# A change to a kernel

A Trainium2 kernel in Tile. Each change is traced through the code before it is run; then its result is given, and at the end why.

## The inputs

The reference program's inputs, by name, type and shape:

~~~text
L0_attn_x: float32 [16, 512, 128]
L0_attn_qkv_w: float32 [384, 128]
L0_attn_qkv_b: float32 [384]
L0_attn_proj_w: float32 [128, 128]
L0_attn_proj_b: float32 [128]
L0_ffn_router_w: float32 [160, 128]
L0_ffn_expert_bias: float32 [160]
L0_ffn_w_gate: float32 [160, 64, 128]
L0_ffn_w_down: float32 [160, 128, 64]
L0_ffn_w_gate_shared: float32 [64, 128]
L0_ffn_w_down_shared: float32 [128, 64]
L0_c: float32 [16, 128]
L0_wmod: float32 [128, 768]
~~~

## The kernel

This version passes the check below.

~~~python
from contextlib import ExitStack
from collections import deque
from types import SimpleNamespace
import concourse.bass as bass
import concourse.tile as tile
from concourse import mybir
from concourse._compat import with_exitstack
FP = mybir.dt.float32
BF = mybir.dt.bfloat16
I32 = mybir.dt.int32
AF = mybir.ActivationFunctionType
ALU = mybir.AluOpType
AX = mybir.AxisListType
PSUM = bass.MemoryType.PSUM
SA, CA, GA, SB, CB, GB = range(6)
NB = 16
S = 512
D = 128
P = 128
NBLK = S // P
H = 16
HD = 8
HP = 32
GH = P // HP
NG = H // GH
NREP = 4
MROW = 96
VW = 168
E = 160
I = 64
NC = E * I // P
GROUPS = (4, 4, 4, 3, 1)
TOPK = 8
FAR = 1e30
LAG = 3
PACE, PACE_SLOTS = 1.3, 0.75
AFTER, LATER, AHEAD, SLACK = 0.8, 3.0, 3.0, 3.0
URGENT = 3
EPS = 1e-5
TOPK_EPS = 1e-9
ROUTED = 2.5
SCALE = HD ** -0.5
def slot_blocks(batches):
    return TOPK * NBLK * batches + NC
NKM = slot_blocks(max(GROUPS))
def spare(batches):
    return 8 if batches > 1 else 6
def heads_of(v):
    return v[:, :, 0 : H * (HD + 1)].rearrange("p n (h e) -> p n h e", e=HD + 1)
@with_exitstack
def block_kernel(ctx: ExitStack, tc: tile.TileContext, t: dict, out: bass.AP):
    nc = tc.nc
    PE, SP = mybir.EngineType.PE, mybir.EngineType.SP
    ctx.enter_context(
        tc.manual_schedule(engines={PE, SP, mybir.EngineType.Activation, mybir.EngineType.DVE})
    )
    const = ctx.enter_context(tc.tile_pool(name="const", bufs=1))
    sb = ctx.enter_context(tc.tile_pool(name="sb", bufs=1))
    now = SimpleNamespace(ps=None, pairs=3)
    steps = Steps()
    vec, act = Counted(nc.vector, steps, "vec"), Counted(nc.scalar, steps, "act")
    def load(name, shape, dt=FP, rows=False, pool=const):
        dst = pool.tile(shape, dt, tag=name, name=name)
        nc.sync.dma_start(out=dst, in_=t[name].partition_broadcast(P) if rows else t[name])
        return dst
    def mm(out_, lhsT, rhs, start=True, stop=True, share=1):
        steps.last = nc.tensor.matmul(out_, lhsT=lhsT, rhs=rhs, start=start, stop=stop).ins
        n = 1
        for d in rhs.shape[1:]:
            n *= d
        steps.work(max(n, 64) * (4 if rhs.dtype == FP else 1) / share / 2400)
    def turned(out_, in_, ident):
        steps.last = nc.tensor.transpose(out_, in_, ident).ins
        steps.work(0.11 if in_.dtype == FP else 0.06)
    xs = {}
    def fetch_x(b):
        xs[b] = sb.tile([P, NBLK, D], FP, tag="x", name="x", bufs=5)
        nc.sync.dma_start(out=xs[b], in_=t["x"][b].rearrange("(n p) d -> p n d", p=P))
    fetch_x(0)
    with tc.tile_pool(name="pmod", bufs=1, space=PSUM) as pp, tc.tile_pool(
        name="smod", bufs=1
    ) as sp:
        mod = modulation(nc, t, const, pp, sp)
        wproj = load("wprojT", [D, D])
        bv, bproj = load("bv", [D, 1], pool=sp), load("bproj", [D, 1], pool=sp)
        bias_e = load("bias_e", [1, E], pool=sp)
        gated = const.tile([D, NB], FP, tag="gated", name="gated")
        pb_ = pp.tile([D, 1], FP)
        mm(pb_, wproj, bv)
        nc.vector.tensor_tensor(bproj, pb_, bproj, ALU.add)
        nc.vector.tensor_scalar(gated, mod[:, GA, :], bproj, None, ALU.mult)
        bias3 = const.tile([3, E], BF, tag="bias3", name="bias3")
        three_ = sp.tile([1, 3, E], BF)
        nc.vector.tensor_copy(three_[:, 0, :], bias_e)
        nc.vector.tensor_tensor(bias_e, bias_e, three_[:, 0, :], ALU.subtract)
        nc.vector.tensor_copy(three_[:, 1, :], bias_e)
        nc.vector.tensor_tensor(three_[:, 2, :], bias_e, three_[:, 1, :], ALU.subtract)
        for i in range(3):
            nc.sync.dma_start(out=bias3[i : i + 1, :], in_=three_[:, i, :])
    attn = ExitStack()
    sa = attn.enter_context(tc.tile_pool(name="attn", bufs=1))
    now.ps = attn.enter_context(tc.tile_pool(name="attn_ps", bufs=1, space=PSUM))
    c = SimpleNamespace(
        ident=load("ident", [P, P]),
        wqk=load("wqk", [D, 2, 2, D], pool=sa),
        bqk=load("bqk", [D, 2, 2], pool=sa),
        turn=load("turn", [D, 2, S], pool=sa),
        wv=load("wvT", [D, D], pool=sa),
        identb=load("identb", [P, P], BF),
        mask_q=load("mask_q", [P, 2, P], BF, pool=sa),
        mask_k=load("mask_k", [P, 2, P], BF, pool=sa),
        wproj=wproj,
        onesb=load("onesb", [P, P], BF),
    )
    def load_rest():
        c.wrout = load("wroutT", [D, E])
        c.wgs = load("wgsT", [D, I])
        c.wds = load("wdsT", [I, D])
        c.ones = load("ones", [P, 1])
        c.earlier = load("earlier", [P, P], BF)
        c.high = load("high", [P, E])
        c.half = load("half", [2, P], BF)
        c.many = load("many", [1, P], BF)
        c.pairs = load("pairs", [NC, 2, NC])
        c.spread = load("spread", [NC, 2, E])
        c.table = load("table", [P, 2, NKM])
    eps = const.tile([P, 1], FP, tag="eps", name="eps")
    nc.vector.memset(eps, EPS)
    minus = const.tile([P, 1], FP, tag="minus", name="minus")
    nc.vector.memset(minus, -1.0)
    zeros = const.tile([P, 2, D], FP, tag="zeros", name="zeros")
    nc.vector.memset(zeros, 0.0)
    def bank2():
        return now.ps.tile([P, 2, S], FP, tag="s", name="s", bufs=now.pairs)
    def bank(shape=None, dt=FP):
        return now.ps.tile(shape or [P, S], dt, tag="o", name="o", bufs=1)
    stat = const.tile([P, 2, NB * NBLK, 2], FP, tag="stat", name="stat")
    def moments(kind, b, blocks):
        for j in blocks:
            six = sb.tile([P, 6], FP, tag="six", name="six", bufs=2)
            vec.bn_stats(six, xs[b][:, j, :])
            vec.bn_aggr(stat[:, kind, b * NBLK + j, :], six)
    def invert(kind, b):
        s = stat[:, kind, b * NBLK : (b + 1) * NBLK, 1]
        act.activation(s, s, AF.Ln, bias=eps)
        act.activation(s, s, AF.Exp, scale=-0.5)
    def offsets(kind, b):
        m = stat[:, kind, b * NBLK : (b + 1) * NBLK, 0]
        s = stat[:, kind, b * NBLK : (b + 1) * NBLK, 1]
        vec.scalar_tensor_tensor(m, m, -1.0, s, ALU.mult, ALU.mult)
    def normalize(y, kind, b):
        for j in range(NBLK):
            n = b * NBLK + j
            act.activation(
                y[:, j, :],
                xs[b][:, j, :],
                AF.Identity,
                bias=stat[:, kind, n, 0:1],
                scale=stat[:, kind, n, 1:2],
            )
    NO_SYNC = mybir.DependencyInfo(mybir.DependencyClass.NoSync, mybir.DependencyReason.DATA)
    SYNC = mybir.DependencyInfo(mybir.DependencyClass.Sync, mybir.DependencyReason.DATA)
    behind = []
    def in_order(ins):
        if behind:
            tc.add_manual_dep(ins, behind[-1].name, NO_SYNC, reason="order of issue")
        behind.append(ins)
    def paced(ins):
        if steps.last is not None:
            tc.add_manual_dep(ins, steps.last.name, SYNC, reason="pace")
        in_order(ins)
    def side(op, *args):
        in_order(getattr(nc.gpsimd, op)(*args).ins)
        return LATER
    reps = []
    for i in range(NREP):
        pair = [
            sa.tile([P, GH, S], BF, tag=f"{side_}rep{i}", name=f"{side_}rep{i}") for side_ in "qk"
        ]
        for rep in pair:
            (in_order(nc.gpsimd.memset(rep, 0.0).ins) if i else nc.vector.memset(rep, 0.0))
        ones_ = pair[1][MROW : MROW + 3]
        (in_order(nc.gpsimd.memset(ones_, 1.0).ins) if i else nc.vector.memset(ones_, 1.0))
        reps.append(pair)
    vs = [sa.tile([P, NBLK, VW], FP, tag=f"v{i}", name=f"v{i}") for i in range(3)]
    for v in vs:
        in_order(nc.gpsimd.memset(v, 0.0).ins)
        in_order(nc.gpsimd.memset(heads_of(v)[:, :, :, HD : HD + 1], 1.0).ins)
    parts = [tc.dram_tile([2, NG, 3 * HD, GH * S], BF, name=f"parts{i}") for i in range(3)]
    done = {}
    def prepare(b):
        for j in range(0, NBLK, 2):
            moments(0, b, (j, j + 1))
            yield
        invert(0, b)
        yield
        offsets(0, b)
        yield
        xn = sa.tile([P, NBLK, D], FP, tag="xn", name="xn")
        normalize(xn, 0, b)
        yield
        pt = bank2()[:, 0, :]
        for j in range(NBLK):
            turned(pt[:, j * P : (j + 1) * P], xn[:, j, :], c.ident)
        hT = sa.tile([D, S], FP, tag="hT", name="hT")
        act.activation(
            hT, pt, AF.Identity, bias=mod[:, SA, b : b + 1], scale=mod[:, CA, b : b + 1]
        )
        for work in (rotate(b, 0, hT), rotate(b, 1, hT), values(b, hT)):
            steps.add(3, work, AFTER)
        yield
    def rotate(b, side_, hT):
        pq = bank2()
        rot = sa.tile([P, 2, S], FP, tag="rot", name="rot", bufs=2)
        for n in range(2):
            mm(pq[:, n, :], c.wqk[:, n, side_, :], hT)
        for n in range(2):
            vec.scalar_tensor_tensor(
                rot[:, n, :],
                pq[:, n, :],
                c.bqk[:, n, side_ : side_ + 1],
                c.turn[:, n, :],
                ALU.add,
                ALU.mult,
            )
        yield
        r = rot[:, 0, :]
        vec.tensor_tensor(r, r, rot[:, 1, :], ALU.add)
        three = sa.tile([P, 3, S], BF, tag="three", name="three", bufs=2)
        act.copy(three[:, 0, :], r)
        yield
        yield side("tensor_tensor", r, r, three[:, 0, :], ALU.subtract)
        act.copy(three[:, 1, :], r)
        yield
        yield side("tensor_tensor", three[:, 2, :], r, three[:, 1, :], ALU.subtract)
        to = parts[b % 3]
        for i in range(3):
            if side_ == 0:
                out_ = to[0].rearrange("g (d i) t -> (g d) i t", i=3)[:, i, :]
            else:
                out_ = to[1][:, HD * i : HD * (i + 1), :]
            nc.sync.dma_start(out=out_, in_=three[:, i, :])
        done[b] = done.get(b, 0) + 1
    def values(b, hT):
        pv = bank2()[:, 0, :].rearrange("p (j d) -> p j d", d=D)
        for j in range(NBLK):
            mm(pv[:, j, :], hT[:, j * P : (j + 1) * P], c.wv)
        act.copy(
            heads_of(vs[b % 3])[:, :, :, 0:HD], pv.rearrange("p j (h d) -> p j h d", d=HD)
        )
        done[b] = done.get(b, 0) + 1
        yield
    def fetch(gg):
        b, g = divmod(gg, NG)
        q, k = (rep[0 : 9 * HD].rearrange("r h t -> r (h t)") for rep in reps[gg % NREP])
        of = parts[b % 3]
        nc.sync.dma_start(out=k, in_=of[1, g].unsqueeze(1).broadcast_to([3 * HD, 3, GH * S]))
        for j in range(3):
            nc.sync.dma_start(out=q[3 * HD * j : 3 * HD * (j + 1)], in_=of[0, g])
    def scores(gg, heads, spans, keys):
        q, k = reps[gg % NREP]
        s = bank2().rearrange("p a t -> p (a t)").rearrange("p (h t) -> p h t", h=len(heads))
        n_bank = len(heads) // 2
        for a, h in enumerate(heads):
            for m, (i, c0) in enumerate(spans):
                first = m == 0 and a % n_bank == 0
                blk = slice(i * P, (i + 1) * P)
                if keys:
                    mm(s[:, a, c0 : c0 + S - P * i], k[:, h, blk], q[:, h, i * P : S], first, False)
                else:
                    n = P * (i + 1)
                    mm(
                        s[:, a, c0 : c0 + n], q[0:MROW, h, blk], k[0:MROW, h, 0:n], first, False
                    )
        mask = c.mask_k if keys else c.mask_q
        for a in range(2):
            if len(heads) == 4:
                c0 = 0 if keys else P
                mm(s[:, 2 * a : 2 * a + 2, c0 : c0 + P], c.identb, mask, False, True)
            elif len(spans) == 2:
                c0 = 0 if keys else 2 * P
                to = s[:, a, c0 : c0 + 2 * P].rearrange("p (n t) -> p n t", n=2)
                mm(to, c.identb, mask, False, True)
            else:
                c0 = 0 if keys else S - P
                mm(s[:, a, c0 : c0 + P], c.identb, mask[:, 0, :], False, True)
        return s
    mins = {}
    def maxima(gg, heads, spans):
        if gg not in mins:
            mins[gg] = sa.tile([P, NBLK, GH], FP, tag="mins", name="mins", bufs=3)
        s = scores(gg, heads, spans, False)
        for i, c0 in spans:
            vec.tensor_reduce(
                mins[gg][:, i, heads.start : heads.stop],
                s[:, :, c0 : c0 + P * (i + 1)],
                AX.X,
                ALU.max,
                negate=True,
            )
    MAXIMA = (
        (range(0, 2), ((3, 0),)),
        (range(2, 4), ((3, 0),)),
        (range(0, 2), ((2, 0), (0, 3 * P))),
        (range(2, 4), ((2, 0), (0, 3 * P))),
        (range(0, 4), ((1, 0),)),
    )
    def shift(gg):
        m = mins.pop(gg)
        ms = sa.tile([P, NBLK, 3, GH], BF, tag="ms", name="ms", bufs=2)
        vec.tensor_copy(ms[:, :, 0, :], m)
        vec.tensor_tensor(m, m, ms[:, :, 0, :], ALU.subtract)
        vec.tensor_copy(ms[:, :, 1, :], m)
        vec.tensor_tensor(ms[:, :, 2, :], m, ms[:, :, 1, :], ALU.subtract)
        yield "o"
        pm = bank([3 * GH, S], BF)
        for j in range(NBLK):
            turned(pm[:, j * P : (j + 1) * P], ms[:, j].rearrange("p i h -> p (i h)"), c.identb)
        mT = sa.tile([3 * GH, S], BF, tag="mT", name="mT", bufs=2)
        act.copy(mT, pm)
        nc.sync.dma_start(out=reps[gg % NREP][0][MROW : MROW + 3], in_=mT)
        shifted.add(gg)
    shifted = set()
    WEIGHTS = {0: (0, 0), 3: (1, 0), 1: (1, P), 2: (2, 0)}
    EXPS = (
        (range(0, 2), ((0, 0),)),
        (range(2, 4), ((0, 0),)),
        (range(0, 2), ((3, 0), (1, P))),
        (range(2, 4), ((3, 0), (1, P))),
        (range(0, 4), ((2, 0),)),
    )
    pts = [
        sa.tile([P, GH, n], FP, tag=f"pT{i}", name=f"pT{i}") for i, n in enumerate((S, S, 2 * P))
    ]
    def exponentials(gg, heads, spans):
        s = scores(gg, heads, spans, True)
        pT = pts[WEIGHTS[spans[0][0]][0]]
        act.activation(pT[:, heads.start : heads.stop, :], s, AF.Exp, scale=SCALE)
    def weighted(gg, i, av):
        b, g = divmod(gg, NG)
        which, c0 = WEIGHTS[i]
        for r in range(GH):
            at = (GH * g + r) * (HD + 1)
            mm(
                av[HP * r : HP * (r + 1), i * P : S],
                vs[b % 3][:, i, at : at + HP],
                pts[which][:, r, c0 : c0 + S - P * i],
                i == 0,
                i == 2,
                share=GH,
            )
    def collect(g, avs, att):
        pt = bank()
        for j in range(NBLK):
            turned(pt[:, j * P : (j + 1) * P], avs[:, j * P : (j + 1) * P], c.ident)
        wide_ = pt.rearrange("p (j h d) -> p j h d", j=NBLK, d=HP)
        rs = sb.tile([P, NBLK, GH], FP, tag="rs", name="rs")
        vec.reciprocal(rs, wide_[:, :, :, HD])
        n = HD * GH
        vec.tensor_tensor(
            att[:, :, g * n : (g + 1) * n].rearrange("p j (h d) -> p j h d", d=HD),
            wide_[:, :, :, 0:HD],
            rs.unsqueeze(3).broadcast_to([P, NBLK, GH, HD]),
            ALU.mult,
        )
    def project(b, att):
        pt = bank2()[:, 0, :]
        for j in range(NBLK):
            turned(pt[:, j * P : (j + 1) * P], att[:, j, :], c.ident)
        aT = sb.tile([D, S], FP, tag="gT", name="aT")
        act.copy(aT, pt)
        yield
        py = bank2()[:, 0, :]
        mm(py, c.wproj, aT)
        yT = sb.tile([D, S], FP, tag="gT", name="yT")
        act.activation(
            yT, py, AF.Identity, bias=gated[:, b : b + 1], scale=mod[:, GA, b : b + 1]
        )
        yield
        pt = bank2()[:, 0, :]
        for j in range(NBLK):
            turned(pt[:, j * P : (j + 1) * P], yT[:, j * P : (j + 1) * P], c.ident)
        vec.tensor_tensor(xs[b], xs[b], pt.rearrange("p (j d) -> p j d", d=D), ALU.add)
        nc.sync.dma_start(out=rest[b], in_=xs[b])
    rest = [tc.dram_tile([P, NBLK, D], FP, name=f"rest{b}") for b in range(NB)]
    rows = [tc.dram_tile([P, NBLK, D], FP, name=f"rows{b}") for b in range(NB)]
    keys = [tc.dram_tile([P, NBLK, E], FP, name=f"keys{b}") for b in range(NB)]
    chosen = [tc.dram_tile([P, NBLK, E], BF, name=f"chosen{b}") for b in range(NB)]
    somes = const.tile([1, len(GROUPS)], I32, tag="somes", name="somes")
    class Group:
        def __init__(self, g):
            self.g, self.size, self.first = g, GROUPS[g], sum(GROUPS[:g])
            self.tb = NBLK * self.size
            self.nk = slot_blocks(self.size)
            self.nq = self.nk // 4
            self.idx = sb.tile([P, self.tb, TOPK], I32, tag=f"idx{g}", name="idx")
            self.pid = sb.tile([1, self.nq, 9], I32, tag=f"pid{g}", name="pid")
            self.some = somes[:, g : g + 1]
            self.m, self.before = [], []
            self.hide = tc.dram_tile([2, self.nk * P], BF, name=f"hide{g}")
            self.xg = tc.dram_tile([self.nk * P, D], FP, name=f"xg{g}")
            self.yg = tc.dram_tile([self.nk * P, D], FP, name=f"yg{g}")
        def clear(self, k):
            to = self.xg
            if k < 0:
                to, k = self.yg[4 * P * (self.nq - spare(self.size)) :, :], -4 - k
            view = to.rearrange("(p n) d -> p n d", p=P)[:, k : k + 4, :]
            nc.sync.dma_start(
                out=view.rearrange("p (a n) d -> p a n d", a=2),
                in_=zeros.unsqueeze(1).broadcast_to([P, 2, 2, D]),
            )
    def route(gr, i):
        b = gr.first + i
        for j in range(0, NBLK, 2):
            moments(1, b, (j, j + 1))
            yield
        invert(1, b)
        pr = bank2()[:, 0, 0 : 2 * D].rearrange("p (n d) -> p n d", d=D)
        for n, kind in enumerate((SB, CB)):
            mm(pr[:, n, :], mod[:, kind, b : b + 1].broadcast_to([D, P]), c.ident)
        row = sb.tile([P, 2, D], FP, tag="row", name="row")
        act.copy(row, pr)
        yield
        offsets(1, b)
        yield
        h = sb.tile([P, NBLK, D], FP, tag="h", name="h")
        normalize(h, 1, b)
        xs.pop(b)
        yield
        full = [P, NBLK, D]
        side("tensor_tensor", h, h, row[:, 1:2, :].broadcast_to(full), ALU.mult)
        yield side("tensor_tensor", h, h, row[:, 0:1, :].broadcast_to(full), ALU.add) + 1.5
        nc.sync.dma_start(out=rows[b], in_=h)
        pt = bank2()[:, 0, :]
        for j in range(NBLK):
            turned(pt[:, j * P : (j + 1) * P], h[:, j, :], c.ident)
        hT = sb.tile([D, S], FP, tag="hT2", name="hT2")
        act.copy(hT, pt)
        yield
        pl = bank2()[:, :, 0 : 2 * E]
        for j in range(NBLK):
            to = pl[:, j // 2, j % 2 * E : (j % 2 + 1) * E]
            mm(to, hT[:, j * P : (j + 1) * P], c.wrout, j % 2 == 0, False)
            mm(to, c.onesb[0:3, :], bias3, False, j % 2 == 1)
        key = sb.tile([P, NBLK, E], FP, tag="prob", name="prob")
        act.activation(
            key.rearrange("p (a j) e -> p a (j e)", a=2), pl, AF.Exp, scale=-1.0
        )
        act.activation(key, key, AF.Identity, bias=minus, scale=-1.0)
        yield
        nc.sync.dma_start(out=keys[b], in_=key)
        top = sb.tile([P, NBLK, TOPK], FP, tag="top", name="top")
        marked = sb.tile([P, NBLK, E], FP, tag="marked", name="marked")
        for j in range(NBLK):
            vec.max(top[:, j, :], key[:, j, :])
            vec.match_replace(
                out=marked[:, j, :],
                in_to_replace=top[:, j, :],
                in_values=key[:, j, :],
                imm_value=1.0,
            )
            if j % 2:
                yield
        m = sb.tile([P, NBLK, E], BF, tag="m", name="m", bufs=max(GROUPS) + 2)
        vec.tensor_scalar(m, marked, 0.0, None, ALU.is_gt)
        nc.sync.dma_start(out=chosen[b], in_=m)
        gr.m.append(m)
        yield
        before = sb.tile([P, E], BF, tag="before", name="before", bufs=max(GROUPS) + 3)
        if i == 0:
            vec.memset(before, 0.0)
            gr.before.append(before)
            before = sb.tile([P, E], BF, tag="before", name="before", bufs=max(GROUPS) + 3)
        two = sb.tile([P, 2, E], BF, tag="two", name="two")
        vec.tensor_tensor(two, m[:, 0:2, :], m[:, 2:4, :], ALU.add)
        vec.tensor_tensor(two[:, 0, :], two[:, 0, :], two[:, 1, :], ALU.add)
        vec.tensor_tensor(before, gr.before[-1], two[:, 0, :], ALU.add)
        gr.before.append(before)
    def place(gr):
        tmp = lambda shape, dt, tag: sb.tile(shape, dt, tag=tag, name=tag)
        nk = gr.nk
        pc = bank2()[:NC, 0, 0:2]
        for a in range(2):
            mm(
                pc[:, a : a + 1],
                gr.before[-1].rearrange("p (k a) -> p a k", a=2)[:, a, :],
                c.onesb[:, 0:1],
            )
        num = tmp([NC, 6], FP, "num")
        whole = tmp([NC, 1], I32, "whole")
        vec.tensor_copy(num[:, 0:1], pc[:, 0:1])
        vec.tensor_tensor(num[:, 1:2], num[:, 0:1], pc[:, 1:2], ALU.add)
        vec.tensor_scalar(whole, num[:, 1:2], float(P - 1), None, ALU.add)
        vec.tensor_scalar(whole, whole, 7, None, ALU.arith_shift_right)
        vec.tensor_scalar(num[:, 2:3], whole, 1.0, None, ALU.max)
        blocks, slots = c.table[:, 0, :nk], c.table[:, 1, :nk]
        yield
        pe = bank2()[:NC, 0, 0:2]
        for a in range(2):
            mm(pe[:, a : a + 1], c.pairs[:, a, :], num[:, 2:3])
        edge = tmp([NC, 2], FP, "edge")
        vec.tensor_copy(edge, pe)
        vec.tensor_scalar(num[:, 3:4], edge[:, 0:1], float(P), None, ALU.mult)
        vec.tensor_tensor(num[:, 4:5], num[:, 0:1], num[:, 3:4], ALU.add)
        vec.tensor_tensor(num[:, 5:6], num[:, 1:2], num[:, 3:4], ALU.add)
        yield
        pb = bank2()[0:1, 0, 0:E]
        for n, col in enumerate((3, 0)):
            mm(pb, num[:, col : col + 1], c.spread[:, n, :], n == 0, n == 1)
        first = tmp([1, 2, E], I32, "first")
        digits = tmp([1, 2, E], BF, "digits")
        vec.tensor_scalar(first[:, 0, :], pb, 1.0, None, ALU.add)
        vec.tensor_scalar(first[:, 1, :], first[:, 0, :], 255, None, ALU.bitwise_and)
        vec.tensor_scalar(first[:, 0, :], first[:, 0, :], 8, None, ALU.logical_shift_right)
        vec.tensor_copy(digits, first)
        yield
        pair = tmp([NC, 2, NKM], FP, "of")
        ended, of = pair[:, 0, :nk], pair[:, 1, :nk]
        vec.tensor_scalar(ended, blocks[:NC, :], edge[:, 1:2], None, ALU.is_ge)
        vec.tensor_scalar(of, blocks[:NC, :], edge[:, 0:1], None, ALU.is_ge)
        vec.tensor_tensor(of, of, ended, ALU.subtract)
        yield
        pp_ = bank2()[0:1, 0, 0:nk]
        mm(pp_, c.ones[:NC, :], ended)
        pid = gr.pid[:, : gr.nq, :]
        four = pp_.rearrange("o (q j) -> o q j", j=4)
        n0 = nk - 4 * spare(gr.size)
        vec.tensor_scalar(gr.some, pp_[:, n0 : n0 + 1], float(NC), None, ALU.is_lt)
        vec.tensor_scalar(pid[:, :, 1:5], four, float(NC - 1), None, ALU.min)
        vec.tensor_scalar(pid[:, :, 0:1], four[:, :, 0:1], float(NC - 4), None, ALU.min)
        vec.tensor_tensor(
            pid[:, :, 5:9],
            pid[:, :, 1:5],
            pid[:, :, 0:1].broadcast_to([1, gr.nq, 4]),
            ALU.subtract,
        )
        yield
        for i in range(gr.size):
            m = gr.m[i]
            eight = tmp([P, NBLK, TOPK], FP, "eight")
            key = tmp([P, NBLK, E], FP, "key")
            pk = bank2()[:, :, 0 : 2 * E]
            for j in range(NBLK):
                terms = [(c.onesb, gr.before[i]), (c.earlier, m[:, j, :])]
                terms += [(c.onesb, m[:, e, :]) for e in range(j)]
                terms += [(c.many, digits[:, 0, :]), (c.onesb[0:1, :], digits[:, 1, :])]
                for n, (w, r) in enumerate(terms):
                    to = pk[:, j // 2, j % 2 * E : (j % 2 + 1) * E]
                    mm(to, w, r, j % 2 == 0 and n == 0, j % 2 == 1 and n == len(terms) - 1)
            vec.tensor_tensor(
                key.rearrange("p (a j) e -> p a (j e)", a=2),
                pk,
                m.rearrange("p (a j) e -> p a (j e)", a=2),
                ALU.mult,
            )
            yield
            for j in range(NBLK):
                vec.max(eight[:, j, :], key[:, j, :])
            yield
            at = gr.idx[:, NBLK * i : NBLK * (i + 1), :]
            low = tmp([P, 2, NBLK, TOPK], I32, "low")
            vec.tensor_scalar(at, eight, 1.0, None, ALU.subtract)
            vec.tensor_scalar(low[:, 0], at, P - 1, 2, ALU.bitwise_and, ALU.logical_shift_left)
            vec.tensor_scalar(low[:, 1], at, 7, 3, ALU.logical_shift_right, ALU.bitwise_and)
            vec.tensor_scalar(at, at, -4 * P, None, ALU.bitwise_and)
            vec.tensor_tensor(at, at, low[:, 0], ALU.add)
            vec.tensor_tensor(at, at, low[:, 1], ALU.add)
            scatters.append((gr, i))
            yield
        yield "o"
        lim = tmp([P, NKM, 2], FP, "lim")[:, :nk, :]
        for a in range(2):
            pl = bank([P, nk])
            mm(pl, num[:, 4 + a : 5 + a].broadcast_to([NC, P]), of)
            vec.tensor_tensor(lim[:, :, a], pl, slots, ALU.is_gt)
            yield "o"
        vec.tensor_tensor(lim[:, :, 1], lim[:, :, 1], lim[:, :, 0], ALU.subtract)
        flat = tmp([P, 2 * NKM], BF, "flat")[:, : 2 * nk]
        vec.tensor_scalar(
            flat, lim.rearrange("p n a -> p (n a)"), 1.0, FAR, ALU.subtract, ALU.mult
        )
        yield "o"
        pa = bank([P, -(-2 * NKM // P) * P], BF)
        for n, c0 in enumerate(range(0, 2 * nk, P)):
            k = min(P, 2 * nk - c0)
            turned(pa[:k, n * P : (n + 1) * P], flat[:, c0 : c0 + k], c.identb)
            hide = sb.tile([P, P], BF, tag="hide", name="hide", bufs=2)
            vec.tensor_copy(hide[:k], pa[:k, n * P : (n + 1) * P])
            for a in range(2):
                nc.sync.dma_start(
                    out=gr.hide[a, c0 * I : (c0 + k) * I].rearrange("(n s) -> n s", s=P),
                    in_=hide[a:k:2],
                )
        yield
    scatters = deque()
    next_rows = deque()
    def look_ahead():
        if scatters:
            gr, i = scatters.popleft()
            h = sb.tile([P, NBLK, D], FP, tag="hs", name="hs", bufs=2)
            nc.sync.dma_start(out=h, in_=rows[gr.first + i])
            next_rows.append((gr, i, h))
    def scattering():
        while True:
            while not next_rows:
                look_ahead()
                yield None
            gr, i, h = next_rows.popleft()
            look_ahead()
            for j in range(NBLK):
                for k in range(TOPK):
                    s = nc.gpsimd.indirect_dma_start(
                        out=gr.xg,
                        out_offset=bass.IndirectOffsetOnAxis(
                            ap=gr.idx[:, NBLK * i + j, k : k + 1], axis=0
                        ),
                        in_=h[:, j, :],
                        in_offset=None,
                    ).ins
                    tc.declare_no_dep(s, group=f"scatter{gr.g}", reason="every slot once")
                    tc.add_to_no_dep_group(f"scatter{gr.g}", s)
                    paced(s)
                    left[gr.g] -= 1
                    yield s
    left = [GROUPS[g] * NBLK * TOPK for g in range(len(GROUPS))]
    moe = SimpleNamespace(sb=None)
    class Quad:
        def __init__(self, gr, q):
            self.gr, self.q = gr, q
            self.rows = slice(4 * q * P, 4 * (q + 1) * P)
            self.alone = False
        def numbers(self, engine, at, n, top):
            return nc.values_load_multi_w_load_instructions(
                self.gr.pid[0:1, self.q, at : at + n],
                engines=[engine],
                min_val=0,
                max_val=top,
                skip_runtime_bounds_check_because="it counts pairs, and is clipped",
            )[1]
        ALONE = {"xs": "a", "xT": "b", "su": "a", "wd": "c", "wq": "d", "y": "b"}
        def tile(self, shape, tag, bufs):
            if self.alone:
                return moe.sb.tile(shape, FP, tag=self.ALONE.get(tag, "alone_" + tag), name=tag)
            return moe.sb.tile(shape, FP, tag=tag, name=tag, bufs=bufs)
        def load(self):
            self.xs = self.tile([P, 4, D], "xs", 4)
            nc.sync.dma_start(
                out=self.xs, in_=self.gr.xg[self.rows, :].rearrange("(p n) d -> p n d", n=4)
            )
        def load_hide(self):
            if self.q % 2 == 0:
                two = moe.sb.tile([2, 2, S], BF, tag="hides", name="hides", bufs=3)
                at = slice(4 * P * self.q, 4 * P * (self.q + 2))
                nc.sync.dma_start(
                    out=two, in_=self.gr.hide[:, at].rearrange("a (n s) -> a n s", s=S)
                )
                self.hide, self.other.hide = two[:, 0, :], two[:, 1, :]
        def load_down(self):
            (p0,) = self.numbers(SP, 0, 1, NC - 4)
            self.wd = self.tile([P, 4, D], "wd", 4)
            nc.sync.dma_start(out=self.wd, in_=t["wdT"][:, bass.ds(p0, 4), :])
        def turn(self):
            pt = now.ps.tile([P, S], FP, tag="turn", name="turn", bufs=2)
            for j in range(4):
                turned(pt[:, j * P : (j + 1) * P], self.xs[:, j, :], c.ident)
            self.xT = self.tile([P, S], "xT", 3)
            act.copy(self.xT, pt)
        def fetch_up(self):
            self.wq = self.tile([P, 4, P], "wq", 3)
            for j, pid in enumerate(self.numbers(mybir.EngineType.DVE, 1, 4, NC - 1)):
                vec.tensor_copy(
                    self.wq[:, j, :], wg[:, bass.ds(pid, 1), :].rearrange("p o n -> p (o n)")
                )
        def up(self):
            pu = now.ps.tile([P, S], FP, tag="up", name="up", bufs=2)
            for j in range(4):
                to = pu[:, j * P : (j + 1) * P]
                mm(
                    to,
                    self.wq[:, j, :],
                    self.xT[:, j * P : (j + 1) * P],
                    j == 0,
                    False,
                )
            mm(pu, c.half, self.hide, False, True)
            self.u = self.tile([P, S], "su", 3)
            act.activation(self.u, pu, AF.Silu)
        def name_down(self):
            self.at = self.numbers(PE, 5, 4, 3)
        def down(self):
            py = now.ps.tile([P, S], FP, tag="down", name="down")
            for j in range(4):
                mm(
                    py[:, j * D : (j + 1) * D],
                    self.u[:, j * P : (j + 1) * P],
                    self.wd[:, bass.ds(self.at[j], 1), :].rearrange("p o n -> p (o n)"),
                )
            y = self.tile([P, 4, D], "y", 2)
            act.copy(y.rearrange("p n d -> p (n d)"), py)
            nc.sync.dma_start(
                out=self.gr.yg[self.rows, :].rearrange("(p n) d -> p n d", n=4), in_=y
            )
    def spare_quads(gr):
        some = nc.values_load_multi_w_load_instructions(
            gr.some, min_val=0, max_val=1,
            skip_runtime_bounds_check_because="it is the result of a comparison",
        )[1][0]
        with tc.If(some != 0):
            for q in range(gr.nq - spare(gr.size), gr.nq):
                quad = Quad(gr, q)
                quad.alone = True
                quad.hide = moe.sb.tile([2, S], BF, tag="alone_hide", name="hide")
                nc.sync.dma_start(out=quad.hide, in_=gr.hide[:, 4 * P * q : 4 * P * (q + 1)])
                for stage in ("load", "load_down", "fetch_up", "turn", "up", "name_down", "down"):
                    getattr(quad, stage)()
    residual = {}
    def shared_expert(b):
        xr = moe.sb.tile([P, NBLK, D], FP, tag="xr", name="xr", bufs=3)
        nc.sync.dma_start(out=xr, in_=rest[b])
        h = moe.sb.tile([P, NBLK, D], FP, tag="hr", name="hr")
        nc.sync.dma_start(out=h, in_=rows[b])
        yield "o"
        pg = bank([P, D])
        mm(pg, mod[:, GB, b : b + 1].broadcast_to([D, P]), c.ident)
        gate = moe.sb.tile([P, D], FP, tag="gate", name="gate", bufs=4)
        act.copy(gate, pg)
        yield "o"
        pt = bank()
        for j in range(NBLK):
            turned(pt[:, j * P : (j + 1) * P], h[:, j, :], c.ident)
        hT = moe.sb.tile([D, S], FP, tag="hrT", name="hrT")
        act.copy(hT, pt)
        wdg = moe.sb.tile([I, D], FP, tag="wdg", name="wdg")
        vec.tensor_tensor(wdg, c.wds, gate[0:I, :], ALU.mult)
        yield "o"
        ph = bank()[:I, :]
        mm(ph, c.wgs, hT)
        us = moe.sb.tile([I, S], FP, tag="us", name="us")
        act.activation(us, ph, AF.Silu)
        yield "o"
        py = bank([P, NBLK, D])
        for j in range(NBLK):
            mm(py[:, j, :], us[:, j * P : (j + 1) * P], wdg)
        vec.tensor_tensor(xr, xr, py, ALU.add)
        residual[b] = [xr, gate, None]
        steps.add(1, weights(b), AFTER)
    def weights(b):
        key = moe.sb.tile([P, NBLK, E], FP, tag="wkey", name="wkey")
        nc.sync.dma_start(out=key, in_=keys[b])
        m = moe.sb.tile([P, NBLK, E], BF, tag="wm", name="wm")
        nc.sync.dma_start(out=m, in_=chosen[b])
        yield LATER
        base = moe.sb.tile([P, NBLK, E], FP, tag="base", name="base")
        vec.tensor_tensor(base, m, c.high.unsqueeze(1).broadcast_to([P, NBLK, E]), ALU.mult)
        eight = moe.sb.tile([P, 2, NBLK, TOPK], FP, tag="weight8", name="weight8")
        yield
        bits = key.bitcast(I32)
        digit = moe.sb.tile([P, NBLK, E], I32, tag="digit", name="digit")
        both = digit.bitcast(FP)
        for n, (by, mask) in enumerate(((16, 0x7FFF), (0, 0xFFFF))):
            vec.tensor_scalar(digit, bits, by, mask, ALU.logical_shift_right, ALU.bitwise_and)
            vec.tensor_tensor(both, base, digit, ALU.add)
            yield
            for j in range(NBLK):
                vec.max(eight[:, n, j, :], both[:, j, :])
                if j % 2:
                    yield
        two = moe.sb.tile([P, 2, NBLK, TOPK], I32, tag="two8", name="two8")
        vec.tensor_copy(two, eight)
        vec.tensor_scalar(two, two, 0xFFFF, None, ALU.bitwise_and)
        vec.tensor_scalar(two[:, 0], two[:, 0], 16, None, ALU.logical_shift_left)
        vec.tensor_tensor(two[:, 0], two[:, 0], two[:, 1], ALU.bitwise_or)
        w = moe.sb.tile([P, NBLK, TOPK], FP, tag="w", name="w", bufs=3)
        vec.reciprocal(w, two[:, 0].bitcast(FP))
        rs = moe.sb.tile([P, NBLK], FP, tag="sum8", name="sum8")
        vec.tensor_reduce(rs, w, AX.X, ALU.add)
        vec.tensor_scalar(rs, rs, TOPK_EPS, None, ALU.add)
        vec.reciprocal(rs, rs)
        vec.tensor_scalar(rs, rs, ROUTED, None, ALU.mult)
        vec.tensor_tensor(w, w, rs.unsqueeze(2).broadcast_to([P, NBLK, TOPK]), ALU.mult)
        residual[b][2] = w
    gathers, sums = deque(), deque()
    def gathering():
        while True:
            while not gathers:
                yield None
            gr, i, j = gathers.popleft()
            got = moe.sb.tile([P, TOPK, D], FP, tag="got", name="got", bufs=LAG + 2)
            for k in range(TOPK):
                s = nc.gpsimd.indirect_dma_start(
                    out=got[:, k, :],
                    out_offset=None,
                    in_=gr.yg,
                    in_offset=bass.IndirectOffsetOnAxis(
                        ap=gr.idx[:, NBLK * i + j, k : k + 1], axis=0
                    ),
                ).ins
                paced(s)
                yield s
            sums.append((gr, i, j, got))
    def combine(gr, i, j, got):
        b = gr.first + i
        xr, gate, w = residual[b]
        vec.tensor_tensor(
            got, got, w[:, j, :].unsqueeze(2).broadcast_to([P, TOPK, D]), ALU.mult
        )
        for n in (4, 2, 1):
            vec.tensor_tensor(got[:, 0:n, :], got[:, 0:n, :], got[:, n : 2 * n, :], ALU.add)
        vec.tensor_tensor(got[:, 0, :], got[:, 0, :], gate, ALU.mult)
        vec.tensor_tensor(xr[:, j, :], xr[:, j, :], got[:, 0, :], ALU.add)
        if j == NBLK - 1:
            nc.sync.dma_start(out=out[b].rearrange("(n p) d -> p n d", p=P), in_=xr)
    NGG = NB * NG
    groups = [Group(g) for g in range(len(GROUPS))]
    clears = deque((gr, k) for gr in groups for k in range(0, gr.nk, 4))
    clears.extend((gr, -4 - 4 * k) for gr in groups for k in range(spare(gr.size)))
    wg = const.tile([D, NC, P], FP, tag="wg", name="wg")
    placed, atts, collected = set(), {}, set()
    def stream(*sources):
        return next((s for s in map(next, sources) if s is not None), None)
    scatter = scattering()
    class Pacer:
        def __init__(self, pace, *sources):
            self.pace, self.sources, self.due = pace, sources, steps.now
        def __call__(self):
            while steps.now >= self.due:
                self.due = max(self.due, steps.now - 4 * self.pace) + self.pace
                if stream(*self.sources) is None:
                    break
    def collecting(gg, avs):
        b, g = divmod(gg, NG)
        if g == 0:
            atts[b] = sb.tile([P, NBLK, D], FP, tag="att", name="att")
        collect(g, avs, atts[b])
        collected.add(gg)
        if g == NG - 1:
            steps.add(2, projecting(b), AFTER)
        yield
    def projecting(b):
        yield from project(b, atts.pop(b))
        (gr,) = (gr for gr in groups if gr.first <= b < gr.first + gr.size)
        steps.add(3, routing(gr, b - gr.first), AFTER)
    def routing(gr, i):
        yield from route(gr, i)
        if i == gr.size - 1:
            steps.add(2, placing(gr), AFTER)
    def placing(gr):
        while gr.g and gr.g - 1 not in placed:
            yield
        yield from place(gr)
        placed.add(gr.g)
    def need(there):
        while not there():
            if not steps.tick():
                steps.skip()
    class Behind:
        gg = av = None
    behind_ = Behind()
    def late(i):
        gg, av = behind_.gg, behind_.av
        if gg is None:
            return
        weighted(gg, i, av)
        if i == 2:
            need(lambda: gg == 0 or gg - 1 in collected)
            avs = sb.tile([P, S], FP, tag="avs", name="avs")
            act.copy(avs, av)
            steps.add(1, collecting(gg, avs), steps.behind() + AFTER, "o")
    def attend(gg, pacer):
        def e(n):
            return lambda: exponentials(gg, *EXPS[n])
        def m(n):
            return lambda: gg + 2 < NGG and maxima(gg + 2, *MAXIMA[n])
        def shift_next():
            if gg + 2 < NGG:
                steps.add(0, shift(gg + 2), steps.behind())
        def w(i):
            return lambda: late(i)
        def first():
            behind_.gg, behind_.av = gg, now.ps.tile([P, S], FP, tag="av", name="av")
            weighted(gg, 0, behind_.av)
        order = (m(0), e(0), m(1), e(1), w(1), m(2), w(3), e(2), m(3), w(2), m(4), e(3), e(4), first)
        need(lambda: gg in shifted)
        for n, item in enumerate(order):
            item()
            if n == 10:
                shift_next()
            if n % 3 == 1 and clears:
                gr, k = clears.popleft()
                gr.clear(k)
            steps.tick()
            pacer()
        if gg + NREP < NGG:
            need(lambda: done.get((gg + NREP) // NG) == 3)
            fetch(gg + NREP)
    nc.scalar.preload_act_table_set("natural_log_exp_and_others")
    fetch_x(1)
    fetch_x(2)
    load_rest()
    steps.add(3, prepare(0))
    need(lambda: done.get(0) == 3)
    fetch(0)
    fetch(1)
    steps.add(3, prepare(1))
    for gg in range(2):
        for heads, spans in MAXIMA:
            maxima(gg, heads, spans)
            steps.tick()
        steps.add(0, shift(gg), steps.behind())
        if gg == 0:
            fetch(2)
            fetch(3)
    need(lambda: done.get(1) == 3)
    pacer = Pacer(PACE, scatter)
    for gg in range(NGG):
        b, g = divmod(gg, NG)
        if g == 0 and b + 2 < NB:
            steps.add(3, prepare(b + 2))
        if g == 2 and b + 3 < NB:
            need(lambda: b < 2 or b - 2 not in xs)
            fetch_x(b + 3)
        attend(gg, pacer)
        k = (gg - 41) // 2
        if gg % 2 and 0 <= k < 8:
            sl = slice(k * NC // 8, (k + 1) * NC // 8)
            nc.sync.dma_start(out=wg[:, sl, :], in_=t["wgT"][:, sl, :])
    for i in (1, 3, 2):
        late(i)
        steps.tick()
    for gr, k in clears:
        gr.clear(k)
    attn.close()
    moe.sb = ctx.enter_context(tc.tile_pool(name="moe", bufs=1))
    now.ps = ctx.enter_context(tc.tile_pool(name="moe_ps", bufs=1, space=PSUM))
    now.pairs = 1
    gather = gathering()
    pacer = Pacer(PACE_SLOTS, scatter, gather)
    quads = [Quad(gr, q) for gr in groups for q in range(gr.nq - spare(gr.size))]
    for even, odd in zip(quads[::2], quads[1::2]):
        even.other, odd.other = odd, even
    shares = deque((gr.first + i) for gr in groups for i in range(gr.size))
    shared_last, gathered_last = None, -1
    def prepare_sums():
        nonlocal shared_last, gathered_last
        if gathers:
            gathered_last = gathers[0][0].first + gathers[0][1]
        if shares and shares[0] <= gathered_last + 1 and (
            shared_last is None or shared_last in residual
        ):
            shared_last = shares.popleft()
            steps.add(1, shared_expert(shared_last))
    def add_up(most):
        while len(sums) > most:
            b = sums[0][0].first + sums[0][1]
            while b not in residual or residual[b][2] is None:
                prepare_sums()
                if not steps.tick():
                    steps.skip()
            combine(*sums.popleft())
    for i in range(-3, len(quads) + 5):
        for stage, q in (
            ("load", i + 3),
            ("load_hide", i),
            ("load_down", i - 1),
            ("fetch_up", i),
            ("turn", i),
            ("up", i - 2),
            ("name_down", i - 3),
            ("down", i - 4),
        ):
            if not 0 <= q < len(quads):
                continue
            quad = quads[q]
            if stage == "load" and quad.q == 0:
                need(lambda: quad.gr.g in placed)
                while left[quad.gr.g]:
                    stream(scatter)
            getattr(quad, stage)()
            if stage == "down" and quad.q == quad.gr.nq - spare(quad.gr.size) - 1:
                spare_quads(quad.gr)
                gathers.extend((quad.gr, k, j) for k in range(quad.gr.size) for j in range(NBLK))
        prepare_sums()
        steps.tick()
        pacer()
        add_up(LAG)
    while stream(gather) is not None:
        steps.tick()
        add_up(2)
        prepare_sums()
    add_up(0)
class Counted:
    def __init__(self, engine, steps, name):
        self.engine, self.steps, self.name = engine, steps, name
        self.rate, self.fixed = (960, 0.15) if name == "vec" else (1200, 0.22)
    def __getattr__(self, op):
        def call(*args, **kwargs):
            n = 1
            for a in (*args, *kwargs.values()):
                k = 1
                for d in getattr(a, "shape", ())[1:]:
                    k *= d
                n = max(n, k)
            us = n / self.rate * (6 if op == "reciprocal" else 1) + self.fixed
            self.steps.follow(self.name, us)
            return getattr(self.engine, op)(*args, **kwargs)
        return call
class Steps:
    def __init__(self):
        self.now = self.free = 0.0
        self.ends = {"vec": 0.0, "act": 0.0}
        self.all, self.last = [], None
    def work(self, us):
        self.now = max(self.now + us, *(e - AHEAD for e in self.ends.values()))
    def follow(self, name, us):
        self.ends[name] = max(self.ends[name], self.now + 0.3) + us
    def behind(self):
        return max(0.0, max(self.ends.values()) - self.now)
    def add(self, rank, steps, delay=0.0, kind=None):
        self.all.append([rank, self.now + delay, kind, steps])
        self.all.sort(key=lambda s: s[0])
    def tick(self, most=2):
        ran = 0
        for s in list(self.all):
            if ran == most:
                break
            if s[1] > self.now or (s[2] == "o" and self.free > self.now):
                continue
            if s[0] > URGENT and self.behind() > SLACK and self.now - s[1] < 1:
                continue
            what = next(s[3], self)
            after = self.now + self.behind()
            if s[2] == "o":
                self.free = after + 0.3
            if what is self:
                self.all.remove(s)
            else:
                s[1] = after + (what if isinstance(what, float) else AFTER)
                s[2] = what if what == "o" else None
            ran += 1
        return ran
    def skip(self):
        self.now = max(
            self.now + 0.1, min(max(s[1], self.free if s[2] else 0.0) for s in self.all)
        )
def modulation(nc, t, const, pp, sp):
    cT = sp.tile([D, NB], FP, name="cT")
    wmod = sp.tile([D, 6 * D], FP, name="wmod")
    nc.sync.dma_start(out=cT, in_=t["cT"])
    nc.sync.dma_start(out=wmod, in_=t["wmod"])
    mod = const.tile([D, 6, NB], FP, tag="mod", name="mod")
    sc = sp.tile([D, NB], FP)
    nc.scalar.activation(sc, cT, AF.Silu)
    pm = pp.tile([D, 6, NB], FP)
    for k in range(6):
        nc.tensor.matmul(
            pm[:, k, :], lhsT=wmod[:, k * D : (k + 1) * D], rhs=sc, start=True, stop=True
        )
    nc.vector.tensor_copy(mod, pm)
    for k in (CA, CB):
        nc.vector.tensor_scalar(mod[:, k, :], mod[:, k, :], 1.0, None, ALU.add)
    for k in (GA, GB):
        g = mod[:, k, :]
        sign = sp.tile([D, NB], FP)
        nc.vector.tensor_scalar(sign, g, 0.0, 2.0, ALU.is_ge, ALU.mult)
        nc.vector.tensor_scalar(sign, sign, 1.0, None, ALU.subtract)
        mag = sp.tile([D, NB], FP)
        nc.vector.tensor_scalar(mag, g, -1.0, None, ALU.mult)
        nc.vector.tensor_tensor(mag, mag, g, ALU.max)
        nc.vector.tensor_scalar(mag, mag, 0.25, None, ALU.max)
        nc.vector.tensor_tensor(g, sign, mag, ALU.mult)
    return mod
_OUT = (NB, S, D)
def _dims():
    import numpy as np
    return np.tile(np.repeat(np.arange(HD), GH), NG)
def _constants():
    import ml_dtypes
    import numpy as np
    bf = ml_dtypes.bfloat16
    half = HD // 2
    freqs = np.float32(1.0) / np.float32(10000.0) ** (
        np.arange(half, dtype=np.float32) / np.float32(half)
    )
    angles = np.arange(S, dtype=np.float32)[:, None] * freqs[None, :].astype(np.float32)
    cos, sin = np.cos(angles).T, np.sin(angles).T
    turn = np.stack(
        [
            np.concatenate([cos, cos])[_dims()],
            np.concatenate([-sin, sin])[_dims()],
        ],
        1,
    )
    above = np.triu(np.ones((P, P), np.float32), k=1) * np.float32(-1e30)
    pair, expert = np.arange(NC), np.arange(E)
    slot, block = np.arange(P), np.arange(NKM)
    return {
        "turn": turn.astype(np.float32),
        "ident": np.eye(P, dtype=np.float32),
        "onesb": np.ones((P, P), bf),
        "ones": np.ones((P, 1), np.float32),
        "earlier": np.triu(np.ones((P, P)), k=1).astype(bf),
        "pairs": np.stack(
            [pair[:, None] < pair[None, :], pair[:, None] <= pair[None, :]], 1
        ).astype(np.float32),
        "spread": np.stack(
            [pair[:, None] == expert // 2, (pair[:, None] == expert // 2) & (expert % 2 == 1)], 1
        ).astype(np.float32),
        "table": np.stack(
            [np.tile(block, (P, 1)), slot[:, None] + P * block[None, :]], 1
        ).astype(np.float32),
        "identb": np.eye(P, dtype=np.float32).astype(bf),
        "mask_q": np.stack([above, above], 1).astype(bf),
        "mask_k": np.stack([above.T, above.T], 1).astype(bf),
        "many": np.full((1, P), 256, bf),
        "high": np.tile((expert + 1) * 65536.0, (P, 1)).astype(np.float32),
        "half": np.repeat(np.eye(2), I, 1).astype(bf),
    }
def kernel(**inputs):
    import numpy as np
    import concourse.bacc as bacc
    from concourse.bass_utils import run_bass_kernel_spmd
    a = {k.removeprefix("L0_"): np.asarray(v) for k, v in inputs.items()}
    order = np.arange(D).reshape(NG, GH, HD).transpose(0, 2, 1).reshape(D)
    both = np.stack([order, order ^ (HD // 2)])
    wqk = a["attn_qkv_w"][: 2 * D].reshape(2, D, D)[:, both]
    bqk = a["attn_qkv_b"][: 2 * D].reshape(2, D)[:, both]
    arrays = {
        "x": a["attn_x"],
        "cT": a["c"].T,
        "wmod": a["wmod"],
        "wqk": wqk.transpose(3, 1, 0, 2),
        "bqk": bqk.transpose(2, 1, 0),
        "wvT": a["attn_qkv_w"][2 * D :].T,
        "bv": a["attn_qkv_b"][2 * D :].reshape(D, 1),
        "wprojT": a["attn_proj_w"].T,
        "bproj": a["attn_proj_b"].reshape(D, 1),
        "wroutT": a["ffn_router_w"].T,
        "bias_e": a["ffn_expert_bias"].reshape(1, E),
        "wgsT": a["ffn_w_gate_shared"].T,
        "wdsT": a["ffn_w_down_shared"].T,
        "wgT": a["ffn_w_gate"].transpose(2, 0, 1).reshape(D, NC, P),
        "wdT": a["ffn_w_down"].transpose(0, 2, 1).reshape(NC, P, D).transpose(1, 0, 2),
    }
    arrays |= _constants()
    nc = bacc.Bacc("TRN2", target_bir_lowering=False, num_devices=1)
    given, aps = {}, {}
    for name, v in arrays.items():
        v = np.ascontiguousarray(v)
        given[f"in_{name}"] = v
        aps[name] = nc.dram_tensor(
            f"in_{name}", v.shape, mybir.dt.from_np(v.dtype), kind="ExternalInput"
        ).ap()
    out = nc.dram_tensor("out", _OUT, FP, kind="ExternalOutput").ap()
    with tile.TileContext(nc) as tc:
        block_kernel(tc, aps, out)
    r = run_bass_kernel_spmd(nc, [given], core_ids=[0])
    return r.results[0]["out"]
~~~

## The check

Each version is built for the chip and then run in the instruction-level simulator with its race detector on. The run must end, and the outputs must be finite and agree with the reference within bounds. A version can fail by a data race, a semaphore race, a deadlock, NaN or inf, wrong values, a read of memory that it has not written, or a refusal by the build. The simulator fills memory that was never written with NaN and refuses most reads of bytes that still belong to an earlier tile. Tile gives a tile its slot at its first write; tiles of one tag take their slots in the order in which the code first writes them, while other ready work may be reordered; a deadlock over slots is found when the kernel is built.

## Change 1, to the kernel above

~~~diff
--- before.py
+++ after.py
@@ -667,10 +667,14 @@
             act.copy(self.xT, pt)
         def fetch_up(self):
             self.wq = self.tile([P, 4, P], "wq", 3)
-            for j, pid in enumerate(self.numbers(mybir.EngineType.DVE, 1, 4, NC - 1)):
-                vec.tensor_copy(
-                    self.wq[:, j, :], wg[:, bass.ds(pid, 1), :].rearrange("p o n -> p (o n)")
-                )
+            for engine, copy, at in (
+                (mybir.EngineType.Activation, act.copy, 0),
+                (mybir.EngineType.DVE, vec.tensor_copy, 2),
+            ):
+                for j, pid in enumerate(self.numbers(engine, 1 + at, 2, NC - 1), at):
+                    copy(
+                        self.wq[:, j, :], wg[:, bass.ds(pid, 1), :].rearrange("p o n -> p (o n)")
+                    )
         def up(self):
             pu = now.ps.tile([P, S], FP, tag="up", name="up", bufs=2)
             for j in range(4):
~~~

### Trace

1. The diff has one hunk, in `Quad.fetch_up`. The four DVE copies `wg[:, pid, :]` to `wq[:, j, :]` become two on ACT and two on DVE. It touches the register reads of `gr.pid`, the tile tagged `wq` (`[128, 4, 128]` fp32, three slots; tag `d` for a spare quad), `wg`, and the modelled times in `Steps`. No shape, tag or PSUM bank changes.

2. Indices by hand. For ACT, `at = 0`: `numbers(engine, 1, 2, NC - 1)` reads pid columns 1 and 2, and `enumerate(..., 0)` gives j = 0, 1. For DVE, `at = 2`: columns 3 and 4, with j = 2, 3. The old form read columns 1..4 for j = 0..3. Each slice gets the same pair as before, and `up` reads all four. The maximum, 79, stays inside `wg`'s 80 pairs.

3. Is the new operand legal on ACT? Source and destination are fp32 SBUF, 128 elements per partition, with the offset in an ACT register loaded by ACT itself. No DVE register is borrowed. The Trainium skill's PSUM page describes ScalarE operands at register-held offsets, and its ScalarE page computes in fp32 and puts copy in every table set. Copy therefore carries the weights without narrowing, next to Silu as well.

4. Who writes the bytes first? `pid[:, :, 1:5]` is written by DVE in `place`, then read by the ACT register load. For a main quad, `need(... in placed)` precedes `load` of quad 0, so the write is traced before the read and gives a tracked RAW across engines. `wg` arrives in eight DMAs at gg = 41, 43, ..., 55: slices 0..9, 10..19, ..., 70..79. All are traced before any quad, and a dynamic slice depends on all of `wg`. Both reads are covered.

5. Slots of `wq`. Quads 0, 1, 2 take three slots and quad 3 reuses quad 0's. Can DVE write j = 2, 3 of the reused slot while PE still reads the old tile? The first write is now ACT's, and DVE's halves do not overlap it, so DVE has no data edge to ACT. DVE's copies are nevertheless accessors of the new tile, whose slot opens only after a release that depends on all accessors of the old one, the matmuls of `up(0)` included. Tile generates these waits for each accessing engine; nothing here is inside a critical section. PE's `up` then needs both writers: j = 0, 1 from ACT and j = 2, 3 from DVE.

6. Can ACT's in-order queue close a cycle? At trip i, ACT issues the copies of `fetch_up(i)`, then `turn(i)`'s copy, then Silu of `up(i - 2)`, then the copy of `down(i - 4)`. The wq copy waits for `up(i - 3)`, issued on PE in trip i - 1. For i = 3 that is `up(0)` in trip 2, which needs xT(0) and wq(0) from trip 0. For i = 10, `up(7)` in trip 9 needs pu's slot from quad 5, freed by Silu in trip 7. The last quad has the same shape. Every wait points backwards in program order, so no cycle forms.

7. Spare quads, under `If`: wq alone uses tag `d` with one slot. ACT writes j = 0, 1, DVE writes 2, 3, `up` reads, and the next spare quad's copies follow. `some` is loaded without an engine list, so ACT takes the branch too, as its other instructions there require.

8. Modelled time. ACT gains 2 * (128/1200 + 0.22) = 0.65 us per quad and DVE loses 2 * (128/960 + 0.15) = 0.57. This moves ticks and gathers. Could `got` (5 slots) be overrun? A pacer call emits at most about five gathers, less than one tile's eight, and `add_up(LAG)` follows, giving at most 3 waiting plus 2 newer. `xr` has 3 slots: b + 1 starts only when the head of `gathers` is in b, so b - 2 has been combined. Both are bounded by counts, not by time.

9. `wkey` and `digit` have one slot and rest on spacing. A batch takes 32 gathers at 0.75 = 24 us. `weights(b)` reads its key for the last time about halfway through its steps, while `weights(b + 1)` must first run `shared_expert`. DVE, with roughly 3.2 us per combine, was already the fuller engine and becomes lighter; ACT rises to about 2.6 us per quad against PE's 2.36. `behind()` stays near `AHEAD`, so the spacing does not clearly shrink. This is an estimate, not a proof.

10. Weighing: the riskiest new access is DVE's write to the reused `wq` slot, closed by the release depending on all accessors. The remaining doubt is the shifted step order of step 9. A pass is forecast.

Verdict before the run: it passes the check (chance of passing: 87 in 100).

### Result

The version deadlocked.

~~~text
DeadlockException: Deadlock detected!
Tile digit_22655 (needed by I-22656, InstTensorScalarPtr from kernel.py::1009) is waiting for a slot of tag 'digit' (without tag= or offset=, a tile's tag is its name) of pool 'moe' (bufs=1); all of that tag's slots are held by digit_22271.
If the tiles on a line above must be live at the same time, raise bufs= for their tag or give some of them another tag.
  line 1158, in kernel: with tile.TileContext(nc) as tc:
~~~

## Trying a fix

The message says that `digit_22655` waits, at I-22656, for the one slot of tag `digit`, still held by `digit_22271`. Only `weights` writes that tag, so a later batch's `weights` wrote its digit before an earlier batch's had traced its last `vec.max` of `both`. DVE issues in order, so the releasing reads stand behind the waiting write. `prepare_sums` only asks for `shared_last in residual`, which holds before `weights` ends. Each step is delayed by `behind()` plus `AFTER`. The two `act.copy` calls lift ACT to about 2.6 us per quad against PE's 2.36, so `behind()` likely sits near `AHEAD` and stretches `weights` across the next batch's start. A repair must order the two generators by completion; a wait at the top of `weights` also covers `wkey`, `base` and `weight8`.

~~~diff
--- before.py
+++ after.py
@@ -750,4 +750,6 @@
         steps.add(1, weights(b), AFTER)
     def weights(b):
+        while b and residual[b - 1][2] is None:
+            yield
         key = moe.sb.tile([P, NBLK, E], FP, tag="wkey", name="wkey")
         nc.sync.dma_start(out=key, in_=keys[b])
~~~

`residual[b - 1][2]` is set after the last operation of the earlier `weights`, so no one-slot tile of the two batches can now interleave. The entry exists, since `shared_expert` runs batch by batch. A waiting generator yields with `AFTER`, and `add_up` ticks or skips until the earlier one ends, so tracing should terminate. The remaining risk is shifted order or a second overlap on other single-slot tags; `xr`, `gate` and `got` stay bounded by counts. Chance of passing: 86 in 100.

The patched version passed the check.

The run confirms that ordering `weights` by batch clears the build; the patched version was not run on a chip. It does not prove that `behind()` sat near `AHEAD`. The patch cures the fault and keeps both ACT copies, giving up an early load of the next batch's `wkey`. "only asks for `shared_last in residual`" is false: `prepare_sums` also tests `shares[0] <= gathered_last + 1`. `routing` still lacks such a gate for `route`'s one-slot tags.

## Why change 1 failed

The rule is this: the slot of a one-slot tag opens for the next tile only after the last use of the earlier one, and an in-order engine cannot pass a waiting write to reach a use that is issued behind it. The tests in `prepare_sums` spaced the starts, but before the change nothing but modelled times kept the later call's `digit` write behind the earlier call's last read. `base`, also one slot, did not block first, so the reads left were likely the second round's `vec.max` calls.

On a chip. The build stops while the instructions are being ordered, so no program exists and nothing reaches a chip.

The trace in hindsight. Step 9 found the place and closed it by estimate: "the spacing does not clearly shrink". Its own figures left little room for that. With `behind()` near `AHEAD`, each plain `yield` costs about 3.0 + 0.8 = 3.8 us, and `yield LATER` about 6. From `steps.add` to the eighth advance, which holds the last read of `digit`, that is 0.8 + 6 + 6 * 3.8 = 29.6 us, longer than the assumed 24 us per batch. The next batch's `digit` write, in its third advance, falls at about 24 + 10.6 = 34.6 us, a margin of 5 us. One combine's 3.2 us of DVE work can erode it, and so can the wait for the next `tick`: the loop over the quads calls it once per trip, about every 2.6 us or more, so each 3.8 us is rounded up to a later trip.

The 24 us also fails in the tail: `while stream(gather) is not None:` calls no pacer, and `add_up` calls `prepare_sums` while the awaited weights are unfinished. Step 9 looked at when the key is last read, which is in the sixth of nine advances and not halfway, and not at the last read of `digit`. Step 6's "no cycle forms" covered only the quads' tiles. The exact overlap needs a run of `Steps`; the missing gate, which the patched version adds, was readable.

To carry over. When a change moves work between engines whose modelled times drive the issue order, check each tag that has fewer slots than the generators that can hold one at once for an explicit gate. Spacing by modelled time holds only for the version that was built, and has to be worked out again after such a change.
